# A change to a kernel

A Trainium2 kernel in raw Bass. Each change is traced through the code before it is run; then its result is given, and at the end why.

## The inputs

From the reference program:

~~~python
kernel_name = 'mk_seq_postln_d2_jaxref_r4_2f2ebc'
~~~

The reference program's inputs, by name, type and shape:

~~~text
L0_attn_x: float32 [8, 512, 256]
L0_attn_past_kv: float32 [16, 16, 16]
L0_attn_W_qkv: float32 [256, 768]
L0_attn_gn_weight: float32 [16]
L0_attn_gn_bias: float32 [16]
L0_ffn_W_fc: float32 [1024, 256]
L0_ffn_ln_w: float32 [1024]
L0_ffn_ln_b: float32 [1024]
L0_ffn_W_proj: float32 [256, 1024]
L1_attn_Wq: float32 [256, 256]
L1_attn_Wk: float32 [256, 256]
L1_attn_Wv: float32 [256, 256]
L1_attn_lambda_params: float32 [4]
L1_attn_g1: float32 [256]
L1_attn_g2: float32 [16]
L1_attn_g3: float32 [256]
L1_attn_W1: float32 [256, 256]
L1_attn_W2: float32 [256, 256]
L1_ffn_w_router: float32 [256, 8]
L1_ffn_wi: float32 [8, 256, 1024]
L1_ffn_wo: float32 [8, 1024, 256]
~~~

## The kernel

This version passes the check below. Parts that the changes do not touch are left out, as marked.

~~~python
from contextlib import ExitStack
import numpy as np
import concourse.bass as bass
from concourse import mybir
F32 = mybir.dt.float32
F32R = mybir.dt.float32r
BF16 = mybir.dt.bfloat16
I32 = mybir.dt.int32
U32 = mybir.dt.uint32
ALU = mybir.AluOpType
ACT = mybir.ActivationFunctionType
AX = mybir.AxisListType
P = 128
BATCH, SEQ, DIM = 8, 512, 256
# ... lines 15 to 17 left out
KD = DIM // P
HEADS, HD = 16, 16
HPK = P // HD
HID = 1024
NH = HID // P
# ... lines 23 to 29 left out
GROUPS = UNIT // P
HALF = 64
RING = 3
RUN = 4
ROWS4 = DIM // RUN
EXPERTS, CAP, TOPK, MGROUPS = 8, 160, 2, 2
TPG = TILES // MGROUPS
ROWS = MGROUPS * CAP
# ... lines 38 to 40 left out
SPARE = CAP - P
PAIRS = TOPK * TPG
def constant_table(names, of_them):
# ... lines 44 to 61 left out
    parts["first"] = np.tile(EXPERTS - np.arange(EXPERTS), (P, 1))
    parts["firsthalf"] = (p % HD < HD // 2).astype(np.float64)[:, None]
    parts["sums"] = np.stack([(p // 32 % 2 == k) / (32.0 * HID) for k in range(2)], 1)
    parts["rmseps"] = np.full((P, 1), RMS_EPS)
    parts["minushalf"] = np.full((P, HEADS), -0.5)
    parts["slots"] = np.tile(np.arange(CAP) + 1, (P, 1))
# ... lines 68 to 77 left out
LAYER0_CONSTS = ("block", "decay", "qdecay", "kdecay", "tiledecay", "even", "odd")
# ... lines 79 to 81 left out
class Signal:
    def __init__(self, net, ctx, name, head=0):
        self.sem = ctx.enter_context(net.nc.semaphore(name))
        self.head = head
        net.signals.append(self.sem)
        if head:
            net.nc.sync.sem_inc(self.sem, head)
    def after(self, count):
        return count + self.head
class Steps:
    def __init__(self, sem):
        self.sem, self.base, self.k = sem, 0, 0
# ... lines 94 to 102 left out
class Net:
    def __init__(self, nc, ctx, args):
        self.nc, self.args, self.ctx = nc, args, ctx
        self.sb = lambda name, shape, dt=F32: ctx.enter_context(nc.sbuf_tensor(name, shape, dt))
        self.passed = ctx.enter_context(nc.semaphore("passed"))
        self.passed_act = ctx.enter_context(nc.semaphore("passed_act"))
        self.passed_pool = ctx.enter_context(nc.semaphore("passed_pool"))
# ... lines 110 to 128 left out
        self.projections = ExitStack()
        self.room = self.att_res[:, :, :].rearrange("p a d -> p (a d)")
        self.wqkvT = self.room[:, 0:KD * 3 * DIM].rearrange("p (k n) -> p k n", k=KD)
        self.layer0 = ExitStack()
        early = lambda name, shape, dt=F32: self.layer0.enter_context(nc.sbuf_tensor(name, shape, dt))
# ... lines 134 to 136 left out
        self.wfcT = early("wfcT", [P, KD, HID], F32R)
# ... lines 138 to 140 left out
        self.signals = []
        self.par_in, self.g_in, self.wr_in = (Signal(self, ctx, n) for n in ("par_in", "g_in", "wr_in"))
        self.signals = []
        self.gnw, self.gnb = early("gnw", [P, KD]), early("gnb", [P, KD])
        self.w0_in, self.gn_in = Signal(self, ctx, "w0_in"), Signal(self, ctx, "gn_in")
        self.u0, self.u1 = early("u0", [P, DIM]), early("u1", [P, DIM])
def retention(net, ctx):
    nc, a = net.nc, net.args
    def sb(name, shape, dt=F32):
        return ctx.enter_context(nc.sbuf_tensor("r_" + name, shape, dt))
# ... lines 151 to 157 stand in the diff
    rT, yT, square = sb("rT", [P, KD, SEQ]), sb("yT", [P, KD, SEQ]), sb("square", [P, P])
    xin = [sb(f"xin{i}", [P, DIM]) for i in range(4)]
    two = range(2)
# ... lines 161 to 191 left out
    xT_ready = sig("xT_ready")
# ... lines 193 to 216 left out
    mv_ready = sig("mv_ready")
    rstd_ready = sig("rstd_ready")
# ... lines 219 to 225 stand in the diff
        with sp.Fori(0, BATCH) as b:
            for t in range(TPB):
# ... lines 228 to 232 left out
    def _(pool):
# ... lines 234 to 272 left out
    def _(act):
        def turn(b, t):
            act.wait_ge(x_turned.sem, x_turned.after(b * TPB + t + 1))
            nc.scalar.activation(xT[t % 2][:, :, :], pX.rearrange("p (k t) -> p k t", k=KD), ACT.Copy)\
                .then_inc(xT_ready.sem, 1)
        def take(b, t):
# ... lines 279 to 281 left out
            nc.scalar.activation(qT[t][:, :, :], pQ, ACT.Copy).then_inc(q_copied.sem, 1)
            nc.scalar.activation(qEO[t][:, :, 0, :], pQ, ACT.Copy, scale=net.table["even"])
            nc.scalar.activation(qEO[t][:, :, 1, :], pQ, ACT.Copy, scale=net.table["odd"])
            heads = pV.rearrange("p (g two e) -> p g two e", two=2, e=HD)
            for odd, half in enumerate((vE, vO)):
                nc.scalar.activation(half[t][:, :].rearrange("p (g two e) -> p g two e", two=2, e=HD)[:, :, odd, :],
                                     heads[:, :, odd, :], ACT.Copy)
            nc.scalar.activation(v[t][:, :], pV, ACT.Copy).then_inc(qv_taken.sem, 1)
        def result(b, t):
# ... lines 291 to 295 left out
            for k in range(KD):
                nc.scalar.activation(rT[:, k, t * P:(t + 1) * P], pR[:, k, :], ACT.Copy, accum_out=gst[:, 0, t, k:k + 1])
# ... lines 298 to 310 left out
        def batch(b, before):
# ... lines 312 to 314 left out
            for t in range(TPB):
# ... lines 316 to 319 left out
                if t == 1 and before:
# ... lines 321 to 323 left out
                elif before:
# ... lines 325 to 332 left out
    def _(pe):
        pe.wait_ge(w_in.sem, w_in.after(32))
        def turn(b, t):
            i = b * TPB + t
            pe.wait_ge(x_in[t].sem, x_in[t].after((b + 1) * 16))
            if t:
                pe.wait_ge(xT_ready.sem, xT_ready.after(i))
# ... lines 340 to 346 left out
        def project(b, t):
            i = b * TPB + t
            first = isinstance(b, int) and t == 0
            pe.wait_ge(xT_ready.sem, xT_ready.after(i + 1))
            if not first:
# ... lines 352 to 359 left out
            if not first:
# ... lines 361 to 367 left out
        def scores(b, t, before):
# ... lines 369 to 372 left out
            if before and t in (0, TPB - 1):
# ... lines 374 to 387 left out
        def carry_in(b, t, turned):
            i = b * TPB + t
            pe.wait_ge(xT_ready.sem, xT_ready.after(turned))
# ... lines 391 to 394 left out
            for half in range(KD):
                pe.matmul(pR[:, half, :], pkv[:, half, :], qT[t][:, half, :],
                          start=(half == 0), stop=False, skip_group_check=True)
            if t:
                pe.wait_ge(state_ready.sem, state_ready.after(b * (TPB - 1) + t))
                pe.wait_ge(qS_ready.sem, qS_ready.after(i + 1))
                for half in range(KD):
                    pe.matmul(pR[:, half, :], state[t % 2][:, half, :], qS[t][:, half, :],
                              start=False, stop=False, skip_group_check=True)
        def mix(b, t):
            i = b * TPB + t
            pe.wait_ge(s_taken.sem, s_taken.after(4 * i + 4))
            for g in range(4):
                half = g // 2
                for r in range(4):
                    rows = slice(32 * r, 32 * r + 32)
                    cols = slice(half * P + 32 * r, half * P + 32 * r + 32)
                    mm = pe.matmul(pR[rows, half, :], (vE, vO)[g % 2][t][:, cols], prob[t % 2][:, r, g, :],
                                   start=False, stop=(g == 3), skip_group_check=True)
# ... lines 414 to 436 left out
        def batch(b, before):
# ... lines 438 to 440 left out
            for t in range(TPB):
# ... lines 442 to 445 left out
                if t == 1 and before:
                    totals(b - 1)
                last = (b, t - 1) if t else (b - 1, TPB - 1) if before else None
                if last:
                    carry_in(*last, b * TPB + min(t + 3, TPB))
                scores(b, t, before)
# ... lines 452 to 456 left out
                if t >= 2 and before:
# ... lines 458 to 468 left out
    def _(dve):
        steps = Steps(dve_step.sem)
        dve.wait_ge(w_in.sem, w_in.after(32))
# ... lines 472 to 517 left out
        def group_var(b):
# ... lines 519 to 526 left out
            dve.tensor_tensor(var, ex2, var, ALU.subtract).then_inc(gvar_ready.sem, 1)
        def group_affine(b):
# ... lines 529 to 536 left out
            dve.tensor_tensor(shift, gnb[:, :], tmp, ALU.subtract).then_inc(affine.sem, 1)
# ... lines 538 to 549 left out
        def norm_rows(b, t):
            i = b * TPB + t
            dve.wait_ge(rstd_ready.sem, rstd_ready.after(i + 1))
            dve.tensor_scalar(flat(i), y1[t][:, :], mv[:, t, 0:1], rstd[:, t:t + 1], ALU.subtract, ALU.mult)
        def batch(b, before):
            take(b, 0)
            for t in range(TPB):
                if t + 1 < TPB:
                    take(b, t + 1)
                if t == 1 and before:
                    group_var(b - 1)
                decay(b, t)
                if t == 1 and before:
# ... lines 563 to 566 left out
                if t >= 2 and before:
# ... lines 568 to 571 left out
            if before:
# ... lines 573 to 585 left out
def rstd_of(pool, steps, out, var, eps, net, scale=1.0):
# ... lines 587 to 602 left out
class Phase:
    def __init__(self, net, ctx, prefix):
        self.net, self.ctx, self.prefix = net, ctx, prefix
    def sb(self, name, shape, dt=F32):
        return self.ctx.enter_context(self.net.nc.sbuf_tensor(f"{self.prefix}_{name}", shape, dt))
# ... lines 608 to 614 stand in the diff
    raw_fc = ph.sb("raw_fc", [P, NH, DIM])
    raw_pj = ph.sb("raw_pj", [P, KD, HID])
# ... lines 617 to 628 left out
    sums, total, quant, turned, taken, step = (ph.sig(n) for n in ("sums", "total", "quant", "turned", "taken", "step"))
    banks = []
    for n in range(5):
        dst = net.wqkvT[:, :, n * DIM:(n + 1) * DIM] if n < 3 else (net.w1T, net.w2T)[n - 3][:, :, :]
        banks.append(([(sq[n], m, k) for k in range(KD) for m in range(KD)], dst))
    SQUARES = len(banks)
    for k in range(KD):
        for c in range(0, NH, 4):
            banks.append(([(raw_fc, c + j, k) for j in range(4)], net.wfcT[:, k, c * P:(c + 4) * P]))
    for c in range(0, NH, 2):
        banks.append(([(raw_pj, m, c + j) for j in range(2) for m in range(KD)],
# ... lines 640 to 646 left out
    nc.all_engine_barrier()
    block = ctx.enter_context(nc.Block())
    @block.sync
    def _(sp):
# ... lines 651 to 653 left out
        for n, name in ((1, "Wk"), (2, "Wv")):
            rows = a["L1_attn_" + name].rearrange("(a i b) n -> i a b n" if n < 2 else "(b a i) n -> i a b n", i=RUN, a=HEADS // RUN)
            for i in range(RUN):
                first = i % 2 * ROWS4
                sp.dma_start(sq[n][first:first + ROWS4, i // 2, :], rows[i]).then_inc(sq_in.sem, 16)
# ... lines 659 to 679 left out
    def _(act):
        for n in range(SQUARES):
            dst = banks[n][1]
            act.wait_ge(turned.sem, turned.after(n + 1))
            nc.scalar.activation(dst, shaped(bank_of(n), dst), ACT.Copy).then_inc(taken_act.sem, 1)
    @block.vector
    def _(dve):
        steps = Steps(step.sem)
# ... lines 688 to 694 left out
        n = float(HID * DIM)
# ... lines 696 to 701 left out
        for j, raw in enumerate((raw_fc, raw_pj)):
            flat = raw[:, :, :].rearrange("p c n -> p (c n)")
# ... lines 704 to 708 left out
        for n in range(SQUARES, len(banks)):
            dst = banks[n][1]
            dve.wait_ge(turned.sem, turned.after(n + 1))
# ... lines 712 to 723 left out
    def _(pe):
# ... lines 725 to 727 left out
        for n, (blocks, _) in enumerate(banks):
# ... lines 729 to 738 left out
            for j, (src, row, col) in enumerate(blocks):
                mm = pe.transpose(bank_of(n)[:, j, :], src[:, row, col * P:(col + 1) * P], net.table["ident"])
            mm.then_inc(turned.sem, 1)
# ... lines 742 to 746 left out
def ternary_ffn(net, ctx):
    nc = net.nc
    ph = Phase(net, ctx, "f")
    two, four = range(2), range(4)
# ... lines 751 to 763 left out
    turned, xh_ready, xl_ready = (ph.sig(n) for n in ("turned", "xh_ready", "xl_ready"))
    up_made, gelued, high, split, squared = ph.sig("up_made"), ph.sig("gelued", 2), ph.sig("high"), ph.sig("split", NH), ph.sig("squared")
    down_made, y_taken = ph.sig("down_made", 4), ph.sig("y_taken", 2 * TPB)
    summed, sums_kept, sums_made, sums_taken = ph.sig("summed", 2), ph.sig("sums_kept"), ph.sig("sums_made"), ph.sig("sums_taken")
# ... lines 768 to 774 stand in the diff
        sp.wait_ge(zero_ready.sem, zero_ready.after(1))
        y_rows = net.y_dram.rearrange("(q a p) d -> q p a d", p=P, q=4)
# ... lines 777 to 781 left out
    def _(pe):
        def turn(b, k):
# ... lines 784 to 786 left out
            mm.then_inc(turned.sem, 1)
# ... lines 788 to 797 left out
        def down(b, c):
# ... lines 799 to 802 left out
            for t in range(TPB):
                out, cols = pY[b % 2][t // 2][:, t % 2, :], slice(t * P, (t + 1) * P)
                pe.matmul(out, gh[c % 4][:, cols], net.wpjT[:, c, :], start=(c == 0 and t % 2 == 0), stop=False, skip_group_check=True)
                mm = pe.matmul(out, gl[c % 4][:, cols], net.wpjT[:, c, :], start=False, stop=(c == NH - 1), skip_group_check=True)
# ... lines 807 to 840 left out
    def _(act):
        def take(b, k):
            act.wait_ge(turned.sem, turned.after(2 * b + k + 1))
            nc.scalar.activation(xh[b % 2][:, k, :], pX[:, :], ACT.Copy).then_inc(xh_ready.sem, 1)
# ... lines 845 to 850 left out
        def high_part(b, c):
# ... lines 852 to 854 left out
            nc.scalar.activation(gh[c % 4][:, :], g[c][:, :], ACT.Copy, scale=net.lnw[:, c:c + 1]).then_inc(high.sem, 1)
        def square(b, c):
            nc.scalar.activation(gg[c][:, :], g[c][:, :], ACT.Square).then_inc(squared.sem, 1)
        def keep_sums(b):
            act.wait_ge(summed.sem, summed.after(2 * b + 2))
            nc.scalar.activation(strips[:, :], pS[:, :], ACT.Copy).then_inc(sums_kept.sem, 1)
# ... lines 861 to 876 left out
    def _(pool):
# ... lines 878 to 895 left out
    def _(dve):
        steps = Steps(step.sem)
        dve.memset(zero_row[:, :], 0.0).then_inc(zero_ready.sem, 1)
        def low(b, k):
            dve.wait_ge(xh_ready.sem, xh_ready.after(2 * b + k + 1))
            dve.tensor_tensor(xl[b % 2][:, k, :], pX[:, :], xh[b % 2][:, k, :], ALU.subtract).then_inc(xl_ready.sem, 1)
        def low_part(b, c):
            n = NH * b + c
            dve.wait_ge(high.sem, high.after(n + 1))
            dve.wait_ge(down_made.sem, down_made.after(n + 1 - 4))
            dve.scalar_tensor_tensor(out=gl[c % 4][:, :], in0=g[c][:, :], scalar=net.lnw[:, c:c + 1], in1=gh[c % 4][:, :],
                                     op0=ALU.mult, op1=ALU.subtract).then_inc(split.sem, 1)
# ... lines 908 to 911 left out
        def moments(b):
# ... lines 913 to 919 left out
            dve.tensor_tensor(var[:, :], both[:, :, 1], var[:, :], ALU.subtract).then_inc(var_ready.sem, 1)
# ... lines 921 to 941 left out
        def norm(b):
            dve.wait_ge(yrs_ready.sem, yrs_ready.after(b + 1))
            for t in range(TPB):
                ins = dve.tensor_scalar(net.x_res[:, b * TPB + t, :], y[:, t, :], ymv[:, t, 0:1], yrs[:, t:t + 1], ALU.subtract, ALU.mult)
            ins.then_inc(steps.sem, 1)
            dve.wait_ge(steps.sem, steps.done(1))
        for k in range(KD):
            low(0, k)
        for b in range(BATCH + 1):
            for c in range(NH):
# ... lines 952 to 957 left out
                if b + 1 < BATCH and c in (3, 6):
                    low(b + 1, (c - 3) // 3)
# ... lines 960 to 968 left out
def attention_inputs(net, ctx):
    nc, a = net.nc, net.args
    ph = Phase(net, ctx, "q")
    two = range(2)
    held = lambda name, shape, dt=F32: net.projections.enter_context(nc.sbuf_tensor(name, shape, dt))
    net.ring = [held(f"t_ring{i}", [P, GROUPS * HEADS // RUN, HALF * RUN]) for i in range(RING)]
    net.q = [held(f"t_q{i}", [P, HEADS, HALF]) for i in two]
    own, net.signals = net.signals, []
    net.ring_zeroed = Signal(net, net.projections, "ring_zeroed")
    net.ring_in = [Signal(net, net.projections, f"ring_in{i}") for i in range(RING)]
    net.q_in = [Signal(net, net.projections, f"q_in{i}") for i in two]
    net.signals = own
# ... lines 981 to 991 left out
    pX = [ph.ps(f"pX{k}", [P, SEQ]) for k in range(KD)]
# ... lines 993 to 1006 stand in the diff
        for b in range(BATCH):
# ... lines 1008 to 1028 left out
    def _(act):
        def take(b, p):
            act.wait_ge(turned.sem, turned.after(b + 1))
            for k in range(KD):
                ins = nc.scalar.activation(xT[p][:, k, :], pX[k][:, :], ACT.Copy, scale=g1[:, k:k + 1])
            ins.then_inc(xT_ready.sem, 1)
        def body(b, p, before, behind):
# ... lines 1036 to 1040 left out
            if behind:
                take(b + 1, 1 - p)
        def clear(r, quarter):
            dst = net.ring[r][:, :, :].rearrange("p c n -> p (c n)")
            n = dst.shape[1] // 4
            nc.scalar.activation(dst[:, quarter * n:(quarter + 1) * n], nothing[:, :].broadcast_to([P, n]), ACT.Copy)\
# ... lines 1047 to 1060 left out
    def _(pe):
        def front(b, p):
            pe.wait_ge(xn_ready.sem, xn_ready.after(b + 1))
            if not (isinstance(b, int) and b == 0):
                pe.wait_ge(xT_ready.sem, xT_ready.after(b))
# ... lines 1066 to 1068 left out
            mm.then_inc(turned.sem, 1)
        def body(b, p, before, behind):
            pe.wait_ge(xT_ready.sem, xT_ready.after(b + 1))
            for n in range(ITEMS):
# ... lines 1073 to 1081 left out
                if n == 3 and behind:
# ... lines 1083 to 1086 left out
    def _(dve):
        steps = Steps(step.sem)
# ... lines 1089 to 1091 left out
        def norm(b, p):
            if not isinstance(b, int) or b >= 2:
                dve.wait_ge(turned.sem, turned.after(b - 1))
# ... lines 1095 to 1097 left out
            ins.then_inc(xn_ready.sem, 1)
        def body(b, p, before, behind):
            if behind:
                norm(b + 1, 1 - p)
            for n in range(ITEMS):
# ... lines 1103 to 1111 left out
                if n < 2:
                    ins = dve.tensor_scalar(res_q[:, n, :], rl[n % 2][:, :], 1.0, qscale[:, :], ALU.subtract, ALU.mult)
                for half in two if n >= 2 else ():
                    dst = res[n // KD][0:ROWS4, :, n % KD * 2 + half]
                    rows = slice(half * ROWS4, (half + 1) * ROWS4)
                    if n < 4:
                        ins = dve.tensor_scalar(dst, rl[n % 2][rows, :], 1.0, None, ALU.subtract)
# ... lines 1119 to 1124 left out
        dve.tensor_tensor(lmb[:, 0:1], lmb[:, 2:3], lmb[:, 3:4], ALU.subtract).then_inc(steps.sem, 1)
# ... lines 1126 to 1130 left out
        dve.tensor_tensor(lmb[:, 1:2], lmb[:, 1:2], lmb[:, 0:1], ALU.subtract).then_inc(steps.sem, 1)
# ... lines 1132 to 1135 left out
def load_queries(net, sp, m):
    for j in range(GROUPS):
        first = (m // 2 * GROUPS + j) * P + m % 2 * HALF
        src = net.q_dram.rearrange("(h e) t -> e h t", e=HD)[:, :, first:first + HALF]
        sp.dma_start(net.q[m % 2][j * HD:(j + 1) * HD, :, :], src).then_inc(net.q_in[m % 2].sem, 16)
def load_diagonal(net, sp, part, m, i):
    runs = HEADS // RUN
    for j in range(GROUPS):
        first = ((m // 2 * GROUPS + j) * P + m % 2 * HALF) * RUN
        src = net.kv_dram[part].rearrange("(a p) t -> p a t", p=HD)[:, :, first:first + HALF * RUN]
        sp.dma_start(net.ring[i % RING][j * HD:(j + 1) * HD, j * runs:(j + 1) * runs, :], src).then_inc(net.ring_in[i % RING].sem, 16)
# ... lines 1147 to 1150 left out
def per_token_attention(net, ctx):
    nc, a = net.nc, net.args
    ph = Phase(net, ctx, "t")
    two = range(2)
# ... lines 1155 to 1171 left out
        ph.sig(n, 4) for n in ("a_made", "a_taken", "t_made", "t_taken", "o_made", "o_taken", "u_made", "u_taken"))
    w_made, w_squared, w_scaled, summed = (ph.sig(n, 2) for n in ("w_made", "w_squared", "w_scaled", "summed"))
# ... lines 1174 to 1180 stand in the diff
        for m in range(1, CHUNKS):
            if m >= 2:
# ... lines 1183 to 1189 left out
    def _(pe):
# ... lines 1191 to 1253 left out
    def _(act):
        def take_scores(n):
            act.wait_ge(a_made.sem, a_made.after(n + 1))
            act.wait_ge(t_made.sem, t_made.after(n - 1))
            nc.scalar.activation(sc[n % 2][:, :, :], pA[n % 2][:, :, :], ACT.Copy).then_inc(a_taken.sem, 1)
        def take_mixes(n):
            act.wait_ge(o_made.sem, o_made.after(n + 1))
            act.wait_ge(u_made.sem, u_made.after(n - 1))
            nc.scalar.activation(mx[n % 2][:, :, :], pO[n % 2][:, :, :], ACT.Copy).then_inc(o_taken.sem, 1)
# ... lines 1263 to 1269 left out
        def square_rows(u, first):
            act.wait_ge(scaled.sem, scaled.after(u + 1))
            for j in range(first, first + 2):
# ... lines 1273 to 1276 left out
            if first + 2 == GROUPS:
# ... lines 1278 to 1294 left out
    def _(dve):
        steps = Steps(step.sem)
# ... lines 1297 to 1372 left out
def attention_mlp_and_route(net, ctx):
    nc, a = net.nc, net.args
    ph = Phase(net, ctx, "m")
    net.wi = [net.sb(f"wi{i}", [P, KD, HID]) for i in range(2)]
    net.wo = [net.sb(f"wo{i}", [P, NH, DIM]) for i in range(2)]
    own, net.signals = net.signals, []
# ... lines 1379 to 1384 stand in the diff
    ac = ph.sb("ac", [P, TPB, DIM])
    aT = ph.sb("aT", [P, KD, SEQ])
# ... lines 1387 to 1397 left out
    copied, turned, aT_ready = (ph.sig(n) for n in ("copied", "turned", "aT_ready"))
    h_made, gelued, y_made, y_taken = ph.sig("h_made"), ph.sig("gelued"), ph.sig("y_made", 2), ph.sig("y_taken", 2)
    s_ready, mv_ready, yrs_ready, xn_ready = (ph.sig(n) for n in ("s_ready", "mv_ready", "yrs_ready", "xn_ready"))
    z_turned, xT_ready, l_made, l_taken = ph.sig("z_turned", 2), ph.sig("xT_ready", 1), ph.sig("l_made", 1), ph.sig("l_taken", 1)
    step, pool_step = ph.sig("step"), ph.sig("pool_step")
    lg = net.lg
    pr, s8, tmp = ph.sb("pr", [P, TILES, EXPERTS]), ph.sb("s8", [P, TILES, EXPERTS]), ph.sb("tmp", [P, TILES, EXPERTS])
    m1 = ph.sb("m1", [P, TILES])
# ... lines 1406 to 1412 stand in the diff
    route, route_in = ph.sb("route", [P, CONSTS.shape[1] - KEPT]), ph.sig("route_in")
    slots, sources = (route[:, at - KEPT:at - KEPT + n] for at, n in (WHERE["slots"], WHERE["sources"]))
# ... lines 1415 to 1420 stand in the diff
        body(0, False, True)
        with eng.Fori(1, GB) as b:
# ... lines 1423 to 1425 left out
            if steps:
# ... lines 1427 to 1434 stand in the diff
            load_expert(net, sp, e, e)
# ... lines 1436 to 1442 left out
    def _(pool):
# ... lines 1444 to 1449 left out
        def body(b, before, behind):
            pool.wait_ge(mv_ready.sem, mv_ready.after(b + 1))
            rstd_of(pool, steps, yrs[:, :], ymv[:, :, 1], LN_EPS, net).then_inc(yrs_ready.sem, 1)
            if behind:
# ... lines 1454 to 1465 left out
    def _(pe):
        pe.wait_ge(net.wr_in.sem, net.wr_in.after(16))
        pe.wait_ge(tables_ready.sem, tables_ready.after(2))
        def turn(b):
# ... lines 1470 to 1475 left out
            mm.then_inc(turned.sem, 1)
# ... lines 1477 to 1493 left out
        def turn_x(b, k):
            if k == 0:
                pe.wait_ge(xn_ready.sem, xn_ready.after(b + 1))
            pe.wait_ge(xT_ready.sem, xT_ready.after(2 * b + k))
# ... lines 1498 to 1500 left out
        def logits(b):
            pe.wait_ge(xT_ready.sem, xT_ready.after(2 * b + 2))
# ... lines 1503 to 1509 left out
        def count(g, kept):
# ... lines 1511 to 1513 left out
            pe.matmul(pC, tri[:, :], chosen.rearrange("p n e -> p (n e)"), start=True, stop=False, skip_group_check=True)
            for n in range(PAIRS - 1):
                behind = PAIRS - 1 - n
                mm = pe.matmul(pC[:, (n + 1) * EXPERTS:], ones[:, :], chosen[:, n:n + 1, :].broadcast_to([P, behind, EXPERTS]),
                               start=False, stop=(behind == 1), skip_group_check=True)
            mm.then_inc(p_made.sem, 1)
        def ids(g):
            if g == 0:
                pe.wait_ge(xT_ready.sem, xT_ready.after(2 * BATCH))
            pe.wait_ge(given_ready.sem, given_ready.after(g + 1))
            for n in range(PAIRS):
# ... lines 1525 to 1532 stand in the diff
                turn_x(b - 1, 0)
            if behind:
                turn(b + 1)
            down(b)
            if before:
                turn_x(b - 1, 1)
            if behind:
                up(b + 1)
            if before:
# ... lines 1542 to 1554 left out
    def _(act):
        def copy(b):
            act.sem_inc(net.passed_act, 1)
            for t in range(TPB):
                att = net.att_res[:, bass.ds(b * TPB + t, 1), :].rearrange("p a d -> p (a d)")
                ins = nc.scalar.activation(ac[:, t, :], att, ACT.Copy)
            ins.then_inc(copied.sem, 1)
        def take(b):
            act.wait_ge(turned.sem, turned.after(b + 1))
            nc.scalar.activation(aT[:, :, :], pX[:, :, :], ACT.Copy).then_inc(aT_ready.sem, 1)
# ... lines 1565 to 1570 left out
        def take_x(b, k):
            act.wait_ge(z_turned.sem, z_turned.after(2 * b + k + 1))
            act.wait_ge(l_made.sem, l_made.after(b))
            nc.scalar.activation(xT[:, k, :], pZ[:, :], ACT.Copy).then_inc(xT_ready.sem, 1)
# ... lines 1575 to 1578 left out
        def body(b, before, behind):
            if behind:
                copy(b + 1)
            if before:
                take_x(b - 1, 0)
            if behind:
                take(b + 1)
            if before:
                take_x(b - 1, 1)
            if behind:
# ... lines 1589 to 1593 left out
        gelu(0)
        all_batches(act, body)
# ... lines 1596 to 1601 stand in the diff
        def rows(b):
            dve.wait_ge(s_ready.sem, s_ready.after(b + 1))
# ... lines 1604 to 1616 left out
        def norm(b):
            dve.wait_ge(yrs_ready.sem, yrs_ready.after(b + 1))
            dve.wait_ge(z_turned.sem, z_turned.after(2 * b))
            for t in range(TPB):
                ins = dve.tensor_scalar(xn[:, t, :], y[:, t, :], ymv[:, t, 0:1], yrs[:, t:t + 1], ALU.subtract, ALU.mult)
            ins.then_inc(xn_ready.sem, 1)
            for t in range(TPB):
                ins = dve.tensor_scalar(tile_of(net, b * TPB + t), y[:, t, :], ymv[:, t, 0:1], yrs[:, t:t + 1], ALU.subtract, ALU.mult)
# ... lines 1625 to 1629 left out
        def choose(g):
# ... lines 1631 to 1637 left out
            dve.tensor_tensor(lgg, lgg, each(m1g), ALU.subtract).then_inc(shifted.sem, 1)
# ... lines 1639 to 1645 left out
            first = net.table["first"].rearrange("p (a e) -> p a e", a=1).broadcast_to([P, TPG, EXPERTS])
            for k in range(TOPK):
# ... lines 1648 to 1650 left out
                dve.tensor_tensor(s8g, prg, each(gate), ALU.is_equal).then_inc(steps.sem, 1)
                dve.wait_ge(steps.sem, steps.done(1))
                dve.tensor_tensor(s8g, s8g, first, ALU.mult).then_inc(steps.sem, 1)
# ... lines 1654 to 1656 left out
                dve.tensor_tensor(chosen, s8g, each(m1g), ALU.is_equal).then_inc(steps.sem, 1)
# ... lines 1658 to 1662 left out
        def give(g):
            chosen = mask[:, g, :, :, :].rearrange("p k t (a e) -> p (k t) a e", a=1).broadcast_to([P, PAIRS, 3, EXPERTS])
            what = sources[:, g * PAIRS * 3:(g + 1) * PAIRS * 3].rearrange("p (n v a) -> p n v a", v=3, a=1)
            dve.wait_ge(mask_ready.sem, mask_ready.after(g + 1))
            dve.tensor_tensor(given[:, g, :, :, :], chosen, what.broadcast_to([P, PAIRS, 3, EXPERTS]), ALU.mult).then_inc(given_ready.sem, 1)
        def place(g):
            dve.wait_ge(p_made.sem, p_made.after(g + 1))
            dve.tensor_tensor(pos[:, :, :].rearrange("p n e -> p (n e)"), pC, mask[:, g, :, :, :].rearrange("p k t e -> p (k t e)"), ALU.mult)\
                .then_inc(p_taken.sem, 1)
            dve.wait_ge(p_taken.sem, p_taken.after(g + 1))
# ... lines 1673 to 1682 stand in the diff
            mine = slice(g * SPARE, (g + 1) * SPARE)
            each = [(pI[g][:, 24 * i:24 * i + 24].rearrange("p (v e) -> p e v", v=3), i) for i in two]
# ... lines 1685 to 1698 left out
        def body(b, before, behind):
            rows(b)
            norm(b)
            if before:
# ... lines 1703 to 1715 left out
        give(1)
        keep_ids(0)
# ... lines 1718 to 1723 stand in the diff
    sp.dma_start(net.wo[p][:, :, :], a["L1_ffn_wo"][bass.ds(e, 1), :, :].rearrange("a (k p) n -> p (a k) n", p=P)).then_inc(net.w_in[p].sem, 16)
def fetch_rows(net, pool, e, r):
# ... lines 1726 to 1729 left out
def experts(net, ctx):
    nc = net.nc
# ... lines 1732 to 1739 stand in the diff
    yo = [ph.sb(f"yo{i}", [P, 3, DIM]) for i in two]
    pX = [ph.ps(f"pX{k}", [P, ROWS]) for k in range(KD)]
    pH = [ph.ps(f"pH{i}", [P, ROWS]) for i in range(4)]
    pD = [ph.ps(f"pD{i}", [P, DIM]) for i in two]
# ... lines 1744 to 1750 stand in the diff
    def in_pairs(eng, body, steps=None, per=0):
        with eng.Fori(0, EXPERTS // 2 - 1) as i:
# ... lines 1753 to 1755 left out
                body(2 * i + p, p, True)
            if steps:
# ... lines 1758 to 1764 stand in the diff
        for e in range(2, EXPERTS):
            sp.wait_ge(d_made.sem, d_made.after(3 * (e - 1)))
            load_expert(net, sp, e, e % 2)
    @block.gpsimd
    def _(pool):
# ... lines 1770 to 1778 left out
        for e in range(EXPERTS):
            if e + 2 < EXPERTS:
                pool.wait_ge(turned.sem, turned.after(e + 1))
# ... lines 1782 to 1791 left out
    def _(pe):
        def front(e, p):
# ... lines 1794 to 1796 left out
            for k in range(KD):
                for r, (r0, n) in enumerate(RTILES):
# ... lines 1799 to 1805 stand in the diff
                    pe.wait_ge(h_split.sem, h_split.after(NH * e + c - 3))
                terms = [(w, x, k) for w, x in ((wih, xh), (wih, xl), (wil, xh)) for k in range(KD)]
                for j, (w, x, k) in enumerate(terms):
                    mm = pe.matmul(pH[c % 4][:, :], w[:, k, c * P:(c + 1) * P], x[p][:, k, :], start=(j == 0), stop=(j == len(terms) - 1))
# ... lines 1810 to 1816 stand in the diff
                    pe.wait_ge(d_act.sem, d_act.after(2 * e + 1))
                elif later(e, 1):
# ... lines 1819 to 1822 left out
                terms = [(h, w, c) for h, w in ((hh, woh), (hh, wol), (hl, woh)) for c in range(NH)]
                for j, (h, w, c) in enumerate(terms):
# ... lines 1825 to 1830 stand in the diff
        def wi_part(e, p):
            act.wait_ge(w_in[p].sem, w_in[p].after(16 * (e - p) + 32))
            if later(e, 1):
                act.wait_ge(h_made.sem, h_made.after(NH * e))
            nc.scalar.activation(wih[:, :, :], wi[p][:, :, :], ACT.Copy).then_inc(wi_high.sem, 1)
        def wo_part(e, p):
            if later(e, 1):
                act.wait_ge(d_made.sem, d_made.after(3 * e))
            nc.scalar.activation(woh[:, :, :], wo[p][:, :, :], ACT.Copy).then_inc(wo_high.sem, 1)
        def body(e, p, behind):
# ... lines 1841 to 1845 left out
            if behind:
                wi_part(e + 1, 1 - p)
            act.wait_ge(yo_free.sem, yo_free.after(e + 1 - 2))
            for r in (0, 2):
                n = DTILES[r][1]
                act.wait_ge(d_made.sem, d_made.after(3 * e + r + 1))
# ... lines 1852 to 1867 stand in the diff
            for k in range(KD):
                ins = dve.tensor_copy(xh[p][:, k, :], pX[k][:, :])
            ins.then_inc(step.sem, 1)
            dve.wait_ge(step.sem, step.after(e + 1))
            for k in range(KD):
                ins = dve.tensor_tensor(xl[p][:, k, :], pX[k][:, :], xh[p][:, k, :], ALU.subtract)
            ins.then_inc(x_split.sem, 1)
        def body(e, p, behind):
            for c in range(NH):
                dve.wait_ge(h_high.sem, h_high.after(NH * e + c + 1))
                dve.scalar_tensor_tensor(out=hl[:, c, :], in0=pH[c % 4][:, :], scalar=0.0, in1=hh[:, c, :],
                                         op0=ALU.max, op1=ALU.subtract).then_inc(h_split.sem, 1)
                if c == 3 and later(e, 1):
                    wo_part(e, p)
            if behind:
                front(e + 1, 1 - p)
                wi_part(e + 1, 1 - p)
# ... lines 1885 to 1892 stand in the diff
    nc = net.nc
    ph = Phase(net, ctx, "c")
# ... lines 1895 to 1899 left out
    stored = [ph.sig(f"stored{i}") for i in range(2)]
    ya_used, ymv_ready, yrs_ready, normed, step, pool_step = (
# ... lines 1902 to 1908 stand in the diff
        steps = Steps(pool_step.sem)
        for b in range(BATCH):
# ... lines 1911 to 1913 left out
    def _(dve):
        steps = Steps(step.sem)
# ... lines 1916 to 1935 left out
        def norm_rows(b):
# ... lines 1937 to 1939 left out
            for t in range(TPB):
                ins = dve.tensor_scalar(yo[b % 2][:, t, :], y[b % 2][:, t, :], ymv[b % 2][:, t, 0:1], yrs[b % 2][:, t, :], ALU.subtract, ALU.mult)
# ... lines 1942 to 1948 left out
    def _(sp):
# ... lines 1950 to 1960 left out
        for st in stored:
# ... lines 1962 to 1981 stand in the diff
            with ExitStack() as ctx:
                done = ctx.enter_context(nc.semaphore("shown"))
                block = ctx.enter_context(nc.Block())
                src = net.att_res if shown == "att" else net.x_res
                @block.sync
                def _(sp):
# ... lines 1988 to 2003 left out
~~~

## The check

Each version is built for the chip and then run in the instruction-level simulator with its race detector on. The run must end, and the outputs must be finite and agree with the reference within bounds. A version can fail by a data race, a semaphore race, a deadlock, NaN or inf, wrong values, a read of memory that it has not written, or a refusal by the build. The simulator fills memory that was never written with NaN and refuses most reads of bytes that still belong to an earlier tile.

## Change 1, to the kernel above

~~~diff
--- before.py
+++ after.py
@@ -151,7 +151,7 @@
     def ps(name, shape):
         return ctx.enter_context(nc.psum_tensor("r_" + name, shape, F32))
     def sig(name, head=0):
-        return Signal(net, ctx, "r_" + name, head)
+        return Signal(net, net.short, "r_" + name, head)
     w, pkv_raw, w_in = net.w, net.pkv_raw, net.w0_in
     pkv = sb("pkv", [P, KD, P])
     gnw, gnb, gn_in = net.gnw, net.gnb, net.gn_in
@@ -219,7 +219,6 @@
     pool_step = sig("pool_step")
     dve_step = sig("dve_step")
     x_rows = a["L0_attn_x"].rearrange("b (t p) d -> (b t) p d", p=P)
-    nc.all_engine_barrier()
     block = ctx.enter_context(nc.Block())
     @block.sync
     def _(sp):
@@ -608,7 +607,7 @@
     def ps(self, name, shape):
         return self.ctx.enter_context(self.net.nc.psum_tensor(f"{self.prefix}_{name}", shape, F32))
     def sig(self, name, head=0):
-        return Signal(self.net, self.ctx, f"{self.prefix}_{name}", head)
+        return Signal(self.net, self.net.short, f"{self.prefix}_{name}", head)
 def prepare(net, ctx):
     nc, a = net.nc, net.args
     ph = Phase(net, ctx, "w")
@@ -768,7 +767,6 @@
     var_ready, rs_ready, rows_ready, yrs_ready = (ph.sig(n) for n in ("var_ready", "rs_ready", "rows_ready", "yrs_ready"))
     q_rs_ready = ph.sig("q_rs_ready", 1)
     step, pool_step = ph.sig("step"), ph.sig("pool_step")
-    nc.all_engine_barrier()
     block = ctx.enter_context(nc.Block())
     @block.sync
     def _(sp):
@@ -993,14 +991,13 @@
     pE = [ph.ps(f"pE{i}", [P, SEQ]) for i in range(4)]
     pV = [ph.ps(f"pV{i}", [P, SEQ]) for i in two]
     lam_ready, exp_lam = (ph.sig(n) for n in ("lam_ready", "exp_lam"))
-    xn_ready, turned, xT_ready = (ph.sig(n, 1) for n in ("xn_ready", "turned", "xT_ready"))
+    xn_ready, turned, xT_ready = (ph.sig(n) for n in ("xn_ready", "turned", "xT_ready"))
     e_made, e_taken, v_made = ph.sig("e_made"), ph.sig("e_taken", 4), ph.sig("v_made")
     item_ready = ph.sig("item_ready", 6)
     stored = [ph.sig(f"stored{n}", 16) for n in range(3)]
     step, nothing_ready = ph.sig("step"), ph.sig("nothing_ready")
     nothing = ph.sb("nothing", [P, 1])
     ITEMS = 3 * KD
-    nc.all_engine_barrier()
     block = ctx.enter_context(nc.Block())
     @block.sync
     def _(sp):
@@ -1174,7 +1171,6 @@
     root_ready, scaled, es_ready, er_ready, done = (ph.sig(n) for n in ("root_ready", "scaled", "es_ready", "er_ready", "done"))
     row_squared, step = ph.sig("row_squared"), ph.sig("step")
     att = net.att_res
-    nc.all_engine_barrier()
     block = ctx.enter_context(nc.Block())
     @block.sync
     def _(sp):
@@ -1379,6 +1375,9 @@
     net.w_in = [Signal(net, net.ctx, f"w_in{i}") for i in range(2)]
     net.xr = [net.sb(f"xr{i}", [P, 3, DIM]) for i in range(2)]
     net.x_in = [Signal(net, net.ctx, f"x_in{i}") for i in range(2)]
+    net.wih, net.wil = (net.sb(n, [P, KD, HID], F32R) for n in ("wih", "wil"))
+    net.woh, net.wol = (net.sb(n, [P, NH, DIM], F32R) for n in ("woh", "wol"))
+    net.w_split = Signal(net, net.ctx, "w_split")
     net.signals = own
     two = range(2)
     wr = net.wr
@@ -1406,7 +1405,7 @@
     big = [P, MGROUPS, TOPK, TPG, EXPERTS]
     mask, pos = ph.sb("mask", big, BF16), ph.sb("pos", [P, PAIRS, EXPERTS])
     posk = ph.sb("posk", [P, MGROUPS, PAIRS])
-    hot = [ph.sb(f"hot{g}", [P, PAIRS, CAP], BF16) for g in two]
+    hot = ph.sb("hot", [P, PAIRS, CAP], BF16)
     given = ph.sb("given", [P, MGROUPS, PAIRS, 3, EXPERTS], BF16)
     tri, ones = ph.sb("tri", [P, P], BF16), ph.sb("ones", [P, P], BF16)
     idf = ph.sb("idf", [P, 2, 2, EXPERTS])
@@ -1415,6 +1414,7 @@
     pI = [pZ, pX[:, 0, :]]
     shifted, exped, mask_ready, p_made, p_taken = (ph.sig(n) for n in ("shifted", "exped", "mask_ready", "p_made", "p_taken"))
     given_ready, hot_ready, ids_made, x_id_ready = (ph.sig(n) for n in ("given_ready", "hot_ready", "ids_made", "x_id_ready"))
+    w_high = ph.sig("w_high")
     x_kept, x_out, tables_ready = ph.sig("x_kept"), ph.sig("x_out"), ph.sig("tables_ready")
     GB = BATCH // MGROUPS
     def all_batches(eng, body, steps=None, per=0):
@@ -1427,8 +1427,7 @@
                 steps.leave(GB - 1)
         for b in range(GB, BATCH):
             body(b, True, b < BATCH - 1)
-    nc.all_engine_barrier()
-    block = ctx.enter_context(nc.Block())
+    block = ctx.enter_context(nc.Block(no_gpsimd_drain=True))
     @block.sync
     def _(sp):
         for e in range(2):
@@ -1525,8 +1524,8 @@
                 if n % 8 == 0:
                     pe.wait_ge(hot_ready.sem, hot_ready.after(4 * g + n // 8 + 1))
                 what = given[:, g, n, :, :].rearrange("p v e -> p (v e)")
-                pe.matmul(pI[g][:, 0:24], hot[g][:, n, 0:P], what, start=(n == 0), stop=(n == PAIRS - 1), skip_group_check=True)
-                mm = pe.matmul(pI[g][:, 24:48], hot[g][:, n, SPARE:CAP], what, start=False, stop=(n == PAIRS - 1), skip_group_check=True)
+                pe.matmul(pI[g][:, 0:24], hot[:, n, 0:P], what, start=(n == 0), stop=(n == PAIRS - 1), skip_group_check=True)
+                mm = pe.matmul(pI[g][:, 24:48], hot[:, n, SPARE:CAP], what, start=False, stop=(n == PAIRS - 1), skip_group_check=True)
             mm.then_inc(ids_made.sem, 1)
         def body(b, before, behind):
             if before:
@@ -1596,6 +1595,9 @@
         take_x(BATCH - 1, 0)
         take_x(BATCH - 1, 1)
         exp(1)
+        act.wait_ge(net.w_in[0].sem, net.w_in[0].after(32))
+        nc.scalar.activation(net.wih[:, :, :], net.wi[0][:, :, :], ACT.Copy).then_inc(w_high.sem, 1)
+        nc.scalar.activation(net.woh[:, :, :], net.wo[0][:, :, :], ACT.Copy).then_inc(w_high.sem, 1)
     @block.vector
     def _(dve):
         steps = Steps(step.sem)
@@ -1673,10 +1675,12 @@
             dve.tensor_reduce(posk[:, g, :], pos[:, :, :], AX.X, ALU.add).then_inc(steps.sem, 1)
             dve.wait_ge(steps.sem, steps.done(1))
         def one_hot(g):
+            if g:
+                dve.wait_ge(ids_made.sem, ids_made.after(g))
             numbers = slots.rearrange("p (a c) -> p a c", a=1).broadcast_to([P, 8, CAP])
             for q in range(4):
                 places = posk[:, g, 8 * q:8 * q + 8].rearrange("p (n a) -> p n a", a=1).broadcast_to([P, 8, CAP])
-                dve.tensor_tensor(hot[g][:, 8 * q:8 * q + 8, :], numbers, places, ALU.is_equal).then_inc(hot_ready.sem, 1)
+                dve.tensor_tensor(hot[:, 8 * q:8 * q + 8, :], numbers, places, ALU.is_equal).then_inc(hot_ready.sem, 1)
         def keep_ids(g):
             dve.wait_ge(ids_made.sem, ids_made.after(g + 1))
             last = slice(P - SPARE, P)
@@ -1718,6 +1722,9 @@
         place(1)
         one_hot(1)
         keep_ids(1)
+        for n, (low, raw, high) in enumerate(((net.wil, net.wi[0], net.wih), (net.wol, net.wo[0], net.woh))):
+            dve.wait_ge(w_high.sem, w_high.after(n + 1))
+            dve.tensor_tensor(low[:, :, :], raw[:, :, :], high[:, :, :], ALU.subtract).then_inc(net.w_split.sem, 1)
 def load_expert(net, sp, e, p):
     a = net.args
     sp.dma_start(net.wi[p][:, :, :], a["L1_ffn_wi"][bass.ds(e, 1), :, :].rearrange("a (k p) n -> p (a k) n", p=P)).then_inc(net.w_in[p].sem, 16)
@@ -1732,8 +1739,7 @@
     ph = Phase(net, ctx, "e")
     two = range(2)
     wi, wo, w_in = net.wi, net.wo, net.w_in
-    wih, wil = (ph.sb(n, [P, KD, HID], F32R) for n in ("wih", "wil"))
-    woh, wol = (ph.sb(n, [P, NH, DIM], F32R) for n in ("woh", "wol"))
+    wih, wil, woh, wol = net.wih, net.wil, net.woh, net.wol
     xr, x_in = net.xr, net.x_in
     xh, xl = ([ph.sb(f"{n}{i}", [P, KD, ROWS], F32R) for i in two] for n in ("xh", "xl"))
     hh, hl = (ph.sb(n, [P, NH, ROWS], F32R) for n in ("hh", "hl"))
@@ -1744,7 +1750,8 @@
     stored, yo_free = [ph.sig(f"stored{i}") for i in two], ph.sig("yo_free", 2)
     turned, x_split, h_made, h_high, h_split, d_made, d_act, d_dve = (
         ph.sig(n, 3) for n in ("turned", "x_split", "h_made", "h_high", "h_split", "d_made", "d_act", "d_dve"))
-    wi_high, wi_split, wo_high, wo_split, step = (ph.sig(n) for n in ("wi_high", "wi_split", "wo_high", "wo_split", "step"))
+    wi_high, wi_split, wo_high, wo_split = (ph.sig(n, 1) for n in ("wi_high", "wi_split", "wo_high", "wo_split"))
+    step = ph.sig("step")
     DTILES = RTILES
     def later(i, n):
         return not isinstance(i, int) or i >= n
@@ -1758,7 +1765,6 @@
                 steps.leave(EXPERTS // 2 - 1)
         body(EXPERTS - 2, 0, True)
         body(EXPERTS - 1, 1, False)
-    nc.all_engine_barrier()
     block = ctx.enter_context(nc.Block())
     @block.sync
     def _(sp):
@@ -1799,7 +1805,7 @@
                     mm = pe.transpose(pX[k][:, r0:r0 + n], xr[p][0:n, r, k * P:(k + 1) * P], net.table["ident"][0:n, 0:n])
             mm.then_inc(turned.sem, 1)
         def body(e, p, behind):
-            pe.wait_ge(wi_split.sem, wi_split.after(e + 1))
+            pe.wait_ge(wi_split.sem, wi_split.after(e))
             pe.wait_ge(x_split.sem, x_split.after(e + 1))
             for c in range(NH):
                 if later(e, 1) or c >= 4:
@@ -1810,7 +1816,7 @@
                 mm.then_inc(h_made.sem, 1)
             if behind:
                 front(e + 1, 1 - p)
-            pe.wait_ge(wo_split.sem, wo_split.after(e + 1))
+            pe.wait_ge(wo_split.sem, wo_split.after(e))
             pe.wait_ge(h_split.sem, h_split.after(NH * (e + 1)))
             for r, (c0, n) in enumerate(DTILES):
                 if r == 2:
@@ -1825,6 +1831,7 @@
                     mm = pe.matmul(pD[r % 2][0:n, :], h[:, c, c0:c0 + n], w[:, c, :], start=(j == 0), stop=(j == len(terms) - 1))
                 mm.then_inc(d_made.sem, 1)
         front(0, 0)
+        pe.wait_ge(net.w_split.sem, net.w_split.after(2))
         in_pairs(pe, body)
     @block.scalar
     def _(act):
@@ -1852,16 +1859,14 @@
                 nc.scalar.activation(yo[p][0:n, r, :], pD[0][0:n, :], ACT.Copy).then_inc(d_act.sem, 1)
             if behind:
                 wo_part(e + 1, 1 - p)
-        wi_part(0, 0)
-        wo_part(0, 0)
         in_pairs(act, body)
     @block.vector
     def _(dve):
         def wi_part(e, p):
-            dve.wait_ge(wi_high.sem, wi_high.after(e + 1))
+            dve.wait_ge(wi_high.sem, wi_high.after(e))
             dve.tensor_tensor(wil[:, :, :], wi[p][:, :, :], wih[:, :, :], ALU.subtract).then_inc(wi_split.sem, 1)
         def wo_part(e, p):
-            dve.wait_ge(wo_high.sem, wo_high.after(e + 1))
+            dve.wait_ge(wo_high.sem, wo_high.after(e))
             dve.tensor_tensor(wol[:, :, :], wo[p][:, :, :], woh[:, :, :], ALU.subtract).then_inc(wo_split.sem, 1)
         def front(e, p):
             dve.wait_ge(turned.sem, turned.after(e + 1))
@@ -1885,8 +1890,6 @@
             dve.wait_ge(yo_free.sem, yo_free.after(e + 1 - 2))
             dve.wait_ge(d_made.sem, d_made.after(3 * e + 2))
             dve.tensor_copy(yo[p][:, 1, :], pD[1][:, :]).then_inc(d_dve.sem, 1)
-        wi_part(0, 0)
-        wo_part(0, 0)
         front(0, 0)
         in_pairs(dve, body)
 def combine(net, ctx):
@@ -1902,7 +1905,6 @@
         ph.sig(n) for n in ("ya_used", "ymv_ready", "yrs_ready", "normed", "step", "pool_step"))
     out_rows = net.out.rearrange("b (t p) d -> b p t d", p=P)
     y_rows = net.y_dram.rearrange("(k b t p) d -> k b p t d", k=TOPK, b=BATCH, p=P)
-    nc.all_engine_barrier()
     block = ctx.enter_context(nc.Block())
     @block.gpsimd
     def _(pool):
@@ -1962,20 +1964,32 @@
             sp.wait_ge(st.sem, st.after(16 * BATCH // 2))
 PHASES = [prepare, retention, ternary_ffn, attention_inputs, per_token_attention, attention_mlp_and_route, experts, combine]
 FINAL = True
+def neighbours(numbers):
+    runs = []
+    for n in sorted(numbers):
+        if runs and runs[-1][1] == n:
+            runs[-1][1] = n + 1
+        else:
+            runs.append([n, n + 1])
+    return runs
 def program(nc, args, out, phases=len(PHASES), shown=False):
     with ExitStack() as whole:
         net = Net(nc, whole, args)
         net.out = out
+        before = ExitStack()
         for phase in PHASES[:phases]:
-            net.signals = []
+            net.signals, net.short = [], ExitStack()
             with ExitStack() as ctx:
                 phase(net, ctx)
             if phase is ternary_ffn:
                 net.layer0.close()
             if phase is per_token_attention:
                 net.projections.close()
-            for sem in net.signals:
-                nc.sync.sem_clear(sem)
+            before.close()
+            before = net.short
+            for first, behind in neighbours(sem.num for sem in net.signals):
+                nc.sync.sem_clear(range(first, behind))
+        before.close()
         net.layer0.close()
         net.projections.close()
         if shown:
~~~

### Trace

1. The hunks in order.
 - `sig` in retention and `Phase.sig` now allocate from `net.short`.
 - The `all_engine_barrier()` before the Block goes in retention, ternary_ffn, attention_inputs, per_token_attention, attention_mlp_and_route, experts and combine. It is not removed in prepare.
 - attention_inputs: `xn_ready`, `turned` and `xT_ready` drop head 1.
 - Route: `net.wih/wil/woh/wol`, `net.w_split` and `w_high` are added. `hot` becomes one buffer and the Block gets `no_gpsimd_drain=True`. Act and DVE split expert 0's weights at the end.
 - Experts: four signals gain head 1, waits move from `after(e + 1)` to `after(e)`, and the first parts disappear. PE waits for `w_split`.
 - `program`: `short` of one phase closes after the next phase, and clears go by ranges.

2. Semaphore lifetime. Can an early engine in phase N+1 touch a semaphore that sync has not yet cleared? Phase N's `short` is kept as `before` while N+1 allocates, so N+1 has other numbers. Sync clears N's numbers before its part of block N+1. N+2 may reuse them, but sync has to finish block N+1 first, and the Block's end is the join on which the passing code's clears already rested. `before.close()` precedes the clear of the newer set and frees only the older, cleared one. `neighbours` turns 5,6,7,9 into [5,8) and [9,10), exactly the listed numbers. Two phases of roughly 20 to 40 signals plus the held ones stay below the 256 on the core that the Trainium skill (overview page) gives, of which some are reserved.

3. Heads. `net.nc.sync.sem_inc(self.sem, head)` no longer stands ahead of a barrier. Can a wait be met by an engine's increments in place of the head? For credit signals, ternary's `down_made` has head 4. DVE waits for n+1, while PE can have made at most n increments, since `down` n needs `split` n. The head is needed, so there is no ambiguity. The wait `t_made.after(n - 1)` is n+3 with at most n made. Route's `z_turned.after(2 * b)` is 2b+2 with 2b made, `xT_ready.after(2 * b + k)` is one above its count, and `l_made.after(b)` is b+1 with b made. `yo_free` at e is e+1 with at most e returned. All need the head.

4. attention_inputs' `turned`. With head 1, norm(2) would wait for 2, which head+1 or two PE increments could meet. The head is now 0: norm(2) waits for 1, norm(3) for 2, and only PE increments. PE's `xT_ready.after(b)` for b=1 is 1, from act alone. That ambiguity is gone.

5. Experts' `h_split`, head 3. PE waits for NH*e+c-3+3: at e=0 the values are 0, 1, 2, 3 and so on, because e is a register in `in_pairs` and `later` is true. DVE may have made c increments by then, so the wait for 1 at c=1 could be met by the head or by DVE. Does something order the head first? PE starts body with `wi_split.after(e)`, which is 1 at e=0. DVE's first `wi_part` inside the loop follows h_split 8, which needs this PE body, so only sync's head meets it. Sync creates `wi_split` after the tuple holding `h_split`, so the `h_split` head has been issued earlier on the same queue. PE has therefore seen it before any matmul. DVE's first increment depends on those matmuls. The suspicion closes on `wi_high, wi_split, wo_high, wo_split = (ph.sig(n, 1) ...)`.

6. Counts for the weights. Act: `wi_high` gets e+1 increments by the time of part e+1, and with the head that is e+2. DVE waits `wi_high.after(e + 1)` = e+2 for that part. PE at e waits e+1 on `wi_split`: head plus e. At e=7 the value is 8, from the head plus parts 1..7.

7. `wo_part` on DVE: `c == 3 and later(e, 1)` is also true at e=0 in the loop. It waits `wo_high.after(0)` = 1, the head, and rewrites `wol` from wo[0] and `woh`. Are those intact? Act rewrites `woh` only in `wo_part(1)`, after `d_made.after(3)`, which follows PE's `h_split.after(8)`, and that follows DVE's c=3. wo[0] is reloaded after `d_made.after(3)` too. The value is identical to the route's. PE reads `wol` after h_split 8, which DVE issues after that rewrite. `wo_split` becomes 2 and PE needs 1; at e=1 PE needs 2, yet its h_split 16 wait follows DVE's part 1. Safe, with the same totals as when the first part stood outside the loop.

8. First writes of the moved weights. In route, act waits `w_in[0].after(32)`, both loads of expert 0, and writes `wih` then `woh`, one `w_high` each. DVE waits 1 then 2, writes `wil` and `wol`, each adding one to `w_split`. PE waits 2 before `in_pairs`. `w_split` is on `net.ctx`, outside the cleared list. Fp32 copy and subtract into F32R in SBUF are the same operand kinds as before. Expert 1 goes through `wi_part(1, 1)` with w_in[1] at 32.

9. `hot` as one buffer. one_hot(1) overwrites what ids(0) reads. `dve.wait_ge(ids_made.sem, ids_made.after(g))` is 1 for g=1 and comes on ids(0)'s last matmul; the Trainium skill (TensorE page) says matmuls complete in order. ids(1) waits hot_ready 5 to 8. PE's ids(0) needs only hot_ready 4, `given_ready` 1 and act's `xT_ready` at 2 * BATCH, all before one_hot(1). A cycle would need ids(0) to wait for group 1's places, and no printed line does.

10. Space in route: four tiles of 8 KiB are 32 KiB more and one `hot` of 32*160*2 = 10 KiB less, so +22 KiB. Printed large tiles: x_res and att_res about 64, wi/wo 32, xr 6, the splits 32, leaving about 70 of the 208 for `ac`, `aT`, hidden activations and small tables. The whole sum is not formable, but no excess is visible. Experts already held the four tiles.

11. `no_gpsimd_drain`: Pool's compute results are awaited by DVE through `yrs_ready`; its row fetches end on `x_in`, held by `net.ctx` and outside the clears. Pool's closing lines are left out, so nothing printed shows a leftover increment on a cleared signal.

12. The riskiest new access is PE's unbarriered `h_split` wait, closed by the `wi_split` head. Next is the reused `hot`, closed by the `ids_made` wait. The remaining risk lies in unprinted signals and space. A pass is expected.

Verdict before the run: it passes the check (chance of passing: 77 in 100).

### Result

The version failed with a semaphore race.

~~~text
SemaphoreRace: PE (I-10506) waits for semaphore $157 e_wo_split >= 1, which can be met by SP (I-8879) (incremented it to 1) and also by DVE (I-9947) (incremented it to 2): on hardware the wait may pass after either.
~~~

## Trying a fix

The wait is PE's `wo_split.after(e)` at e=0, which is 1. SP's 1 is the head that the change added. DVE's 2 is `wo_part` at `c == 3`: `e` is a loop register, so `later(e, 1)` holds for expert 0. DVE passed only `wo_high`'s head, and PE only `wi_split`'s; SP issues both before `wo_split`'s head. DVE's increment is therefore ordered after neither PE's wait nor that head. Since DVE runs a part for every expert, 0 included, no head is needed: PE should count `e + 1` increments from DVE alone. Reordering the heads would leave PE's count one part short. `wi_high`, `wi_split` and `wo_high` have no part for expert 0 inside the loop, and keep their heads.

~~~diff
--- before.py
+++ after.py
@@ -1751,5 +1751,6 @@
     turned, x_split, h_made, h_high, h_split, d_made, d_act, d_dve = (
         ph.sig(n, 3) for n in ("turned", "x_split", "h_made", "h_high", "h_split", "d_made", "d_act", "d_dve"))
-    wi_high, wi_split, wo_high, wo_split = (ph.sig(n, 1) for n in ("wi_high", "wi_split", "wo_high", "wo_split"))
+    wi_high, wi_split, wo_high = (ph.sig(n, 1) for n in ("wi_high", "wi_split", "wo_high"))
+    wo_split = ph.sig("wo_split")
     step = ph.sig("step")
     DTILES = RTILES
@@ -1817,5 +1818,5 @@
             if behind:
                 front(e + 1, 1 - p)
-            pe.wait_ge(wo_split.sem, wo_split.after(e))
+            pe.wait_ge(wo_split.sem, wo_split.after(e + 1))
             pe.wait_ge(h_split.sem, h_split.after(NH * (e + 1)))
             for r, (c0, n) in enumerate(DTILES):
~~~

All increments of `wo_split` now come from DVE in queue order. PE waits for 1 to 8, and DVE makes exactly eight, one per expert. Part 0 needs only `h_high` up to c=3 and the `wo_high` head, both available before PE reaches this wait, so no deadlock arises. Semaphore and space totals stay the same. The remaining risk is a second race over another unbarriered head, in a left-out line of experts, or a fault in combine, which the stop hid. Chance of passing: 82 in 100.

The patched version passed the check.

The run confirms that `wo_split` without its head, with PE waiting for 1 to 8, passes; the patched version was not run on a chip. The patch cures the fault and gives up nothing: `h_split` already put DVE's part before PE's reads. "DVE passed only `wo_high`'s head, and PE only `wi_split`'s" is false: `turned` and `x_split` at 4 include heads too, also issued earlier. Nor is `wo_high`'s head sure to be "available before PE reaches this wait": nothing orders it there, since SP issues it after the `wi_split` head that PE passed. SP's issue of it does not depend on PE's wait, and that is enough to rule out a deadlock. The two edits were tested only together.

## Why change 1 failed

For a wait for at least a count, an increment that the wait did not count races when it could meet the wait in place of a counted one and is ordered neither after the wait nor after the increments that the wait counted. The message names the two increments here: SP's head to 1, and DVE's to 2. Before the change, `wo_part(0, 0)` ahead of the loop let every `wo_split` increment come from DVE.

By the code, only the checker objects: `w_split` >= 2 came before, and `h_split.after(NH * (e + 1))` follows `wo_part` on DVE, a strict FIFO per the Trainium skill (TensorE page).

The trace in hindsight. Step 7 held the fault. It wrote "`wo_split` becomes 2 and PE needs 1" and asked only whether the data were intact, closing with "Safe". It assumed that ordered data settles the semaphore. Who could meet that 1 was never asked.

Step 5 asked exactly this for `h_split` and closed it because the `wi_split` head is issued later. The same argument fails for `wo_split`, whose head comes last in its tuple.

Step 7's "the same totals" is true but missed that the first unit had moved from DVE to SP. Step 6 counted `wi_split` and `wi_high` and left `wo_split` out. Step 12 named `h_split` as the riskiest wait; its closure stands. Step 12 was wrong that the remaining risk lay in unprinted signals and space: the head, the wait and the increment of `wo_split` are all printed, and the patched version changes printed lines alone.

To carry over. When a start credit from one engine replaces an increment that another engine used to make, list for every wait each engine that can meet its value, including a loop's first trip where a guard on a register is always true. Two such engines are safe together where the uncounted increment is ordered after the wait or after the counted ones. A later wait that protects the data does not order the semaphore.
